# A change to a kernel

A Trainium2 kernel in raw Bass. Each change is traced through the code before it is run; then its result is given, and at the end why.

## The inputs

From the reference program:

~~~python
kernel_name = 'mk_prb_d1_jaxref_r4_7ad9c8'
~~~

The reference program's inputs, by name, type and shape:

~~~text
L0_attn_x: float32 [4, 1024, 256]
L0_attn_qkv_w: float32 [256, 768]
L0_attn_qkv_b: float32 [768]
L0_attn_rq_w: float32 [256, 64]
L0_attn_rq_b: float32 [64]
L0_attn_rkv_w: float32 [256, 128]
L0_attn_rkv_b: float32 [128]
L0_attn_rout_w: float32 [64, 256]
L0_attn_rout_b: float32 [256]
L0_attn_out_w: float32 [256, 256]
L0_attn_out_b: float32 [256]
L0_attn_gl_w: float32 [16, 1]
L0_attn_gr_w: float32 [16, 1]
L0_ffn_gate_w: float32 [64, 256]
L0_ffn_gate_bias: float32 [64]
L0_ffn_We_gate: float32 [64, 256, 128]
L0_ffn_We_up: float32 [64, 256, 128]
L0_ffn_We_down: float32 [64, 128, 256]
L0_ffn_Ws_gate: float32 [256, 128]
L0_ffn_Ws_up: float32 [256, 128]
L0_ffn_Ws_down: float32 [128, 256]
~~~

## The kernel

This version passes the check below. Parts that the changes do not touch are left out, as marked.

~~~python
from contextlib import ExitStack
import concourse.bass as bass
import concourse.mybir as mybir
from concourse.alu_op_type import AluOpType as ALU
ACT = mybir.ActivationFunctionType
AX_X = mybir.AxisListType.X
F32 = mybir.dt.float32
I32 = mybir.dt.int32
U32 = mybir.dt.uint32
BF16 = mybir.dt.bfloat16
P = 128
B, S, D = 4, 1024, 256
T = B * S
NB = T // P
BPS = S // P
DC = D // P
H, HD = 16, 16
HPC = P // HD
NPAIR = H // 2
# ... lines 20 to 25 stand in the diff
PPC = NPAIR // DC
E, F, K = 64, 128, 8
G, TG = 8, 4
EPG = E // G
SCALE = 2.5
TILES = (T * K + E * (P - 1)) // P // 4 * 4 + 4
# ... lines 32 to 36 left out
XN = 8
# ... lines 38 to 43 left out
ROWS = 4
# ... lines 45 to 47 left out
SCATTER_HALVES = 30
FILL = 3e38
EPS = 1e-5
NEG = -1e30
FLOOR = -1e20
TINY = 1e-30
def build(nc, A, out):
    with ExitStack() as ctx:
        def sb(name, shape, dt=F32):
            return ctx.enter_context(nc.sbuf_tensor(name, shape, dt))
        def ps(name, shape):
            return ctx.enter_context(nc.psum_tensor(name, shape, F32))
        def sem(name):
            return ctx.enter_context(nc.semaphore(name))
        x_all = sb("x_all", [P, NB, D])
        xT_all = sb("xT_all", [P, NB, DC, P])
# ... lines 64 to 68 left out
        wrout = sb("wrout", [P, D + H])
# ... lines 70 to 72 left out
        gateT = sb("gateT", [P, DC, E])
        bqk = sb("bqk", [P, 2 * DC])
        bv = sb("bv", [P, H, HD + 1])
        brq = sb("brq", [P, 1])
        brk = sb("brk", [P, 1])
        brv = sb("brv", [P, LD])
        bout = sb("bout", [P, D])
        gl = sb("gl", [P, HD])
        gr = sb("gr", [P, HD])
# ... lines 82 to 89 stand in the diff
        mean = sb("mean", [P, NB])
        mdif = sb("mdif", [P, NB])
        var = sb("var", [P, NB])
        std = sb("std", [P, NB])
        rstd = sb("rstd", [P, NB])
        shared_mem = sb("shared_mem", [P, 5 * NB * E])
        table = lambda n: shared_mem[:, n * NB * E:(n + 1) * NB * E].rearrange("p (t e) -> p t e", t=NB)
        ra_t, rb_t, scores_t, sc_t = (table(n) for n in (0, 1, 3, 4))
        assert RING * WE <= 3 * NB * E
# ... lines 99 to 101 left out
        gbias = sb("gbias", [P, E])
        lower = sb("lower", [P, G, G])
        before = sb("before", [P, P], BF16)
# ... lines 105 to 111 left out
        sel_b = sb("sel_b", [P, NB, E], BF16)
        per_e = sb("per_e", [P, 6, E])
        tile_no_i = sb("tile_no_i", [P, QT], I32)
        tile_no = sb("tile_no", [P, QT])
        tile_cmp = sb("tile_cmp", [P, QT, E])
        tile_e = sb("tile_e", [P, QT])
        tile_ei = sb("tile_ei", [P, QT], I32)
        expert_row = sb("expert_row", [1, QT * P], I32)
        pair_row = sb("pair_row", [1, QT * P // 2], I32)
        ends_row = sb("ends_row", [1, E], I32)
# ... lines 122 to 139 stand in the diff
        lpr = sb("lpr", [P, LH, NLAT])
        lprT = sb("lprT", [P, 2, P])
        lden = sb("lden", [P, LH])
        lrec = sb("lrec", [P, LH])
        lat = sb("lat", [P, P])
        latT = sb("latT", [P, P])
        remote_z = sb("remote_z", [P, D + H])
        remote = remote_z[:, 0:D].rearrange("p (h d) -> p h d", h=H)
        den1 = sb("den1", [P, H])
        met = sb("met", [1, 4])
        rec = sb("rec", [P, H])
        local = sb("local", [P, H, HD])
        zl = sb("zl", [P, H])
        z = sb("z", [P, H])
        tz = sb("tz", [P, H])
# ... lines 155 to 173 stand in the diff
        hs = sb("hs", [F, P])
        hsT = sb("hsT", [F, P])
        psQ = ps("psQ", [P, 512])
        psV = ps("psV", [P, 512])
        psS = ps("psS", [P, 2, 512])
        psT = ps("psT", [P, 2, 512])
        psM = ps("psM", [P, 512])
        psO = ps("psO", [P, 512])
        turn_banks = (psT[:, 0, :], psT[:, 1, :], psM[:], psO[:])
        logit_banks = (psS[:, 0, :], psS[:, 1, :], psQ[:], psV[:])
# ... lines 184 to 204 left out
        xn_out = [sem(f"xn_out{j}") for j in range(XN)]
        x_biased = sem("x_biased")
        xT_staged = sem("xT_staged")
        masks_staged = sem("masks_staged")
        pool_sums = sem("pool_sums")
        gdif_ready = sem("gdif_ready")
        pooled = sem("pooled")
# ... lines 212 to 220 stand in the diff
        hs_ready = sem("hs_ready")
        hs_kept = sem("hs_kept")
        s_ready = sem("s_ready")
        masked = sem("masked")
        probs = sem("probs")
        probs_turned = sem("probs_turned")
        prT_ready = sem("prT_ready")
        pv_pair = sem("pv_pair")
        o_kept = sem("o_kept")
# ... lines 230 to 296 left out
        def _(sp):
# ... lines 298 to 305 left out
            with nc.allow_non_contiguous_dma("biases, one value a partition"):
# ... lines 307 to 327 left out
                ):
                    sp.dma_start(dst, src).then_inc(w_in, 16)
                sp.wait_ge(wrout_cleared, 1)
                sp.dma_start(wrout[LD:LD + 1, 0:D], A["L0_attn_rout_b"].rearrange("(a d) -> a d", a=1)).then_inc(w_in, 16)
            for i in range(NB):
                sp.wait_ge(xn_staged, i + 1)
                sp.dma_start(xn_tiles[i], xn_st[:, i % XN, :]).then_inc(xn_out[i % XN], 16)
# ... lines 335 to 347 left out
            for j in range(XN):
                sp.wait_ge(xn_out[j], 16 * (NB // XN))
# ... lines 350 to 356 left out
            sp.wait_ge(probs_turned, HALF * NPAIR)
            sp.wait_ge(masked, 2 * HALF * NPAIR)
            sp.wait_ge(probs, 2 * HALF * NPAIR)
# ... lines 360 to 383 left out
        def _(pool):
            steps = 0
            def after(ins):
                nonlocal steps
                steps += 1
                ins.then_inc(pool_order, 1)
                pool.wait_ge(pool_order, steps)
            def fill(v, value, tests):
                for pattern, base, mult, op in tests:
                    after(nc.gpsimd.affine_select(out=v, in_=v, compare_op=op, fill=value, base=base,
                                                  pattern=pattern, channel_multiplier=mult))
            nc.gpsimd.memset(wrout[LD:P, :], 0.0).then_inc(wrout_cleared, 1)
            pool.wait_ge(wrout_cleared, 1)
            after(nc.gpsimd.memset(ident[:], 0.0))
            fill(ident[:], 1.0, [([[-1, P]], 0, 1, ALU.not_equal)])
            after(nc.gpsimd.memset(eps[:], EPS))
            pool.sem_inc(ident_ready, 1)
            nc.gpsimd.memset(zeros, 0.0).then_inc(zeros_ready, 1)
            after(nc.gpsimd.memset(ones[:], 1.0))
            after(nc.gpsimd.memset(before[:], 1.0))
            fill(before[:], 0.0, [([[1, P]], -1, -1, ALU.is_ge)])
            after(nc.gpsimd.memset(lower[:], 1.0))
            fill(lower[:], 0.0, [([[1, G], [-1, G]], -1, 0, ALU.is_ge)])
            after(nc.gpsimd.iota(tile_no_i[:], pattern=[[P, QT]], base=0, channel_multiplier=1))
            after(nc.gpsimd.tensor_copy(tile_no[:], tile_no_i[:]))
            after(nc.gpsimd.memset(own_head[:], HD ** -0.5))
# ... lines 410 to 427 stand in the diff
            after(nc.gpsimd.memset(lat[:], 0.0))
            after(nc.gpsimd.memset(lat[:, LD:LD + 1], 1.0))
            nc.gpsimd.memset(pooledT[:], 0.0).then_inc(consts, 1)
            pool.wait_ge(w_in, W_ALL)
            nc.gpsimd.tensor_scalar(brk[:], brk[:], float(CH), None, ALU.mult).then_inc(brk_ready, 1)
            def gate_column(dst, src, g, n):
                by_head = lambda x: x.rearrange("p (h d) -> p h d", d=HD)
                prod = by_head(gate_mul[:, 0:n * HD])
                after(nc.gpsimd.tensor_tensor(prod, by_head(src), g[:].unsqueeze(1).broadcast_to([P, n, HD]), ALU.mult))
                half = HD // 2
                while half > 1:
                    after(nc.gpsimd.tensor_tensor(prod[:, :, 0:half], prod[:, :, 0:half], prod[:, :, half:2 * half], ALU.add))
                    half //= 2
                after(nc.gpsimd.tensor_tensor(dst, prod[:, :, 0], prod[:, :, 1], ALU.add))
            after(nc.gpsimd.tensor_copy(wv[:, :, :, 0:HD].rearrange("p c h d -> p (c h) d"),
                                        wv_in.rearrange("p c (h d) -> p (c h) d", d=HD)))
# ... lines 444 to 448 left out
            with pool.Fori(0, NB // 2) as g:
                for j in range(2):
# ... lines 451 to 453 left out
                    nc.gpsimd.tensor_tensor(x_all[:, i, :], x_all[:, i, :], bout[:], ALU.add).then_inc(x_biased, 1)
# ... lines 455 to 468 left out
            def pace(half, pairs, first):
# ... lines 470 to 474 left out
                elif not first or multiplied > 0:
                    pool.wait_ge(pv_pair, pairs + multiplied)
                    pool.sem_inc(blocks_begun, 1)
            def scatter(j, g, first=False, last=False):
# ... lines 479 to 486 left out
                for k in range(K):
                    n = j * K + k
                    at = n * SCATTER_HALVES // (ROWS * K)
# ... lines 490 to 517 left out
            def gather(j, g, first=False, last=False):
# ... lines 519 to 531 left out
                for k in range(K):
                    n = j * K + k
                    if isinstance(g, int) and g == 0:
                        at = n * 3 // 4
# ... lines 536 to 559 left out
        def _(pe):
            mm = nc.tensor.matmul
# ... lines 562 to 599 left out
            def project_qk(i, nth):
                pe.wait_ge(xT_staged, i + 1)
                if nth:
                    pe.wait_ge(hs_ready, i)
                for m in range(2 * DC):
                    for c in range(DC):
                        last = mm(psQ[:, m * P:(m + 1) * P], wqk[:, c, m * P:(m + 1) * P], xTs[:, c, :],
                                  start=(c == 0), stop=(c == DC - 1))
                last.then_inc(qk_ready, 1)
            def project_v(i, nth):
                if nth > 1:
                    pe.wait_ge(acc_done, i - 1)
                if nth:
                    pe.wait_ge(v_kept, DC * i)
                    pe.wait_ge(rq_kept, i)
                for c in range(DC):
                    mm(psV[:, 0:D + H], xTs[:, c, :], wv[:, c].rearrange("p h d -> p (h d)"), start=(c == 0), stop=(c == DC - 1))
                for c in range(DC):
# ... lines 618 to 624 stand in the diff
                        last = mm(psQ[:, n * P:(n + 1) * P], w[:, c, :], xTs[:, c, :], start=(c == 0), stop=(c == DC - 1))
                last.then_inc(sh_ready, 1)
            def turn_mixed(i, live):
                pe.wait_ge(mixed_ready, i + 1)
                if live:
                    pe.wait_ge(v_kept, DC * (i + 2))
# ... lines 631 to 633 left out
                for c in range(DC):
                    last = nc.tensor.transpose(psV[:, c * P:(c + 1) * P],
                                               mixed[:].rearrange("p h d -> p (h d)")[:, c * P:(c + 1) * P], ident[:])
                last.then_inc(mixed_turned, 1)
            def out_project(i):
                pe.wait_ge(mixedT_ready, i + 1)
                pe.wait_ge(hs_kept, i + 1)
                for c in range(DC):
                    mm(psV[:, D:2 * D], mixedT[:, c, :], wout[:, c, :], start=(c == 0), stop=False)
                mm(psV[:, D:2 * D], hsT[:], wsd[:], start=False, stop=True).then_inc(out_ready, 1)
            def scores(i, p, nth):
                n = i * NPAIR + p
                c = p // PPC
                if p % PPC == 0:
                    pe.wait_ge(q_kept, DC * i + c + 1)
# ... lines 649 to 680 stand in the diff
                    pe.wait_ge(remote_kept, i)
                for c in range(DC):
                    mm(psM[:, 0:NLAT], wrkv[:, c, :], pooledT[:, c, 0, :], start=(c == 0), stop=(c == DC - 1))
                for c in range(DC):
                    last = mm(psM[:, NLAT:NLAT + LD], pooledT[:, c, :, :].rearrange("p a n -> p (a n)"), wrkv[:, c, LD:2 * LD],
                              start=(c == 0), stop=(c == DC - 1))
                last.then_inc(lat_kv, 1)
            def latent_scores(i):
                pe.wait_ge(rk_kept, 3 * i + 3)
                pe.wait_ge(rq_kept, i + 1)
                mm(psM[:, 0:LH * NLAT], rqT[:], rkz[:].rearrange("p h n -> p (h n)"), start=True, stop=True).then_inc(lat_s, 1)
            def latent_turn(i):
                pe.wait_ge(lat_p, i + 1)
                flat = lpr[:].rearrange("p h n -> p (h n)")
                for n in range(2):
                    last = nc.tensor.transpose(psM[:, n * P:(n + 1) * P], flat[:, n * P:(n + 1) * P], ident[:])
                last.then_inc(lat_turned, 1)
            def latent_values(i):
                pe.wait_ge(lprT_ready, i + 1)
                for n in range(LH // 2):
                    last = mm(psM[:, 2 * n * (LHD + 1):2 * (n + 1) * (LHD + 1)], lprT[:, n, :],
                              rv[:, 2 * n:2 * n + 2, :].rearrange("p h d -> p (h d)"), start=True, stop=True)
                last.then_inc(lat_o, 1)
            def latent_out_turn(i):
                pe.wait_ge(lat_kept, i + 1)
                nc.tensor.transpose(psM[:, 0:P], lat[:], ident[:]).then_inc(lat_oT, 1)
            def latent_project(i):
                pe.wait_ge(latT_ready, i + 1)
                mm(psM[:, D - H:2 * D], latT[:], wrout[:], start=True, stop=True).then_inc(remote_ready, 1)
            def body(i, nth, live=True, tail=True, last_tail=True, ahead=True):
# ... lines 711 to 720 stand in the diff
                        latent_out_turn(i - 1)
                    if s == 0 and tail and last_tail:
                        out_project(i - 2)
                    if s == 1 and live:
                        project_v(i, nth)
                    if s == 1 and tail:
                        latent_project(i - 1)
                    if s == 2 and live:
                        shared(i)
                    if s == 3 and live:
                        latent_kv(i, nth)
                    if s < 3 and tail:
# ... lines 733 to 738 stand in the diff
                        project_qk(i + 1, 2)
                    if s == 7 and live:
                        latent_values(i)
                    if s == 7 and tail:
                        turn_mixed(i - 1, live)
            def attention(start):
                nth = min(start, 2)
                project_qk(start, nth)
                body(start, nth, tail=False, last_tail=False)
# ... lines 748 to 750 left out
                body(start + HALF - 1, 2, ahead=False)
                body(start + HALF, 2, live=False)
# ... lines 753 to 784 left out
            def round_of(g, first, final):
# ... lines 786 to 788 left out
                for j in range(PE_ROUND):
# ... lines 790 to 794 left out
                    after = experts_of(u + j + 1) if more else None
# ... lines 796 to 813 left out
        def _(act):
            def keep_std(n):
                t = slice(n * PER, (n + 1) * PER)
                act.wait_ge(mv_done, 7 * (n + 1))
                nc.scalar.activation(std[:, t], var[:, t], ACT.Sqrt, bias=eps[:]).then_inc(std_done, 1)
            def keep_xT(m):
                act.wait_ge(xn_turned, m + 1)
                nc.scalar.copy(xT_all[:, 2 * m:2 * m + 2, :, :].rearrange("p n c t -> p (n c t)"), turn_banks[m % 4]).then_inc(xT_kept, 1)
# ... lines 822 to 826 left out
            nc.scalar.copy(gateT[:].rearrange("p c e -> p (c e)"), psM[:, 0:DC * E]).then_inc(gw_ready, 1)
# ... lines 828 to 832 left out
                    keep_xT(m)
                keep_std(n)
            for m in range(PER, NX * PER // 2):
                keep_xT(m)
# ... lines 837 to 856 stand in the diff
                    act.wait_ge(mixed_ready, i)
                nc.scalar.copy(remote_z[:], psM[:, D - H:2 * D]).then_inc(remote_kept, 1)
            def gate_tanh(i):
                act.wait_ge(z_ready, i + 1)
                nc.scalar.activation(tz[:], z[:], ACT.Tanh, scale=0.5).then_inc(tz_ready, 1)
            def keep_mixedT(i, nth):
# ... lines 863 to 865 left out
                nc.scalar.copy(mixedT[:].rearrange("p c t -> p (c t)"), psV[:, 0:D]).then_inc(mixedT_ready, 1)
            def shared_tanh(i, nth):
                act.wait_ge(sh_ready, i + 1)
                if nth:
                    act.wait_ge(hs_ready, i)
                nc.scalar.activation(tg[:], psQ[:, 0:P], ACT.Tanh, scale=0.5).then_inc(tg_ready, 1)
            act.wait_ge(ranks_kept, 1)
            def exps(i, p, nth):
                n = i * NPAIR + p
                if p >= 4 or nth:
                    act.wait_ge(probs_turned, n - 3)
                for par in range(2):
                    act.wait_ge(masked, 2 * n + par + 1)
                    nc.scalar.activation(pr[:, p % 4, par, :], sm[:, p % 4, par, :], ACT.Exp,
                                         bias=nmax[:, p % 4, par:par + 1], scale=-1.0).then_inc(probs, 1)
            def keep_prT(i, p, nth):
                n = i * NPAIR + p
# ... lines 883 to 889 stand in the diff
                    act.wait_ge(lat_turned, i)
                nc.scalar.activation(lpr[:], lneg[:], ACT.Exp, scale=-1.0).then_inc(lat_p, 1)
            def keep_lprT(i):
                act.wait_ge(lat_turned, i + 1)
                nc.scalar.copy(lprT[:].rearrange("p a t -> p (a t)"), psM[:, 0:2 * P]).then_inc(lprT_ready, 1)
            def keep_latT(i):
                act.wait_ge(lat_oT, i + 1)
                nc.scalar.copy(latT[:], psM[:, 0:P]).then_inc(latT_ready, 1)
            def keep_hs(i, nth):
                act.wait_ge(hs_ready, i + 1)
                if nth:
                    act.wait_ge(out_ready, i)
# ... lines 902 to 916 stand in the diff
                        keep_prT(i - 1, s + NPAIR - 2, nth - 1)
                    if s >= 2 and live:
# ... lines 919 to 937 stand in the diff
                    body(i, 2)
                body(start + HALF - 1, 2, ahead=False)
                body(start + HALF, 2, live=False)
            def keep_tiles(j, u, first):
# ... lines 942 to 944 left out
                nc.scalar.copy(xsT[:, j % 2].rearrange("p a c t -> p (a c t)"), psT[:, j % 2, :]).then_inc(xsT_ready, 1)
            def silu(j, u, first):
# ... lines 947 to 949 left out
                nc.scalar.activation(sgT[:, j % 2, :, :], psS[:, j % 2, :].rearrange("p (a n) -> p a n", a=2)[:, :, 0:P],
# ... lines 951 to 978 left out
            act.wait_ge(masked, 2 * HALF * NPAIR)
            act.wait_ge(pv_pair, HALF * NPAIR)
# ... lines 981 to 986 left out
        def _(dve):
            v = nc.vector
            def measure(n):
# ... lines 990 to 994 left out
                v.tensor_tensor(mean[:, t], stats[:, t, 1], stats[:, t, 4], ALU.add).then_inc(mv_done, 1)
                v.tensor_tensor(mdif[:, t], stats[:, t, 1], stats[:, t, 4], ALU.subtract).then_inc(mv_done, 1)
                v.tensor_tensor(var[:, t], stats[:, t, 2], stats[:, t, 5], ALU.add).then_inc(mv_done, 1)
                dve.wait_ge(mv_done, 7 * n + 3)
                v.tensor_scalar(mean[:, t], mean[:, t], 0.5, None, ALU.mult).then_inc(mv_done, 1)
                v.tensor_tensor(mdif[:, t], mdif[:, t], mdif[:, t], ALU.mult).then_inc(mv_done, 1)
                v.tensor_scalar(var[:, t], var[:, t], 1.0 / D, None, ALU.mult).then_inc(mv_done, 1)
                dve.wait_ge(mv_done, 7 * n + 6)
                v.scalar_tensor_tensor(var[:, t], mdif[:, t], 0.25, var[:, t], ALU.mult, ALU.add).then_inc(mv_done, 1)
            def normalise(n):
# ... lines 1005 to 1008 left out
                for i in range(n * PER, (n + 1) * PER):
                    if i >= XN:
                        dve.wait_ge(xn_turned, (i - XN) // 2 + 1)
                        dve.wait_ge(xn_out[i % XN], 16 * (i // XN))
                    v.tensor_scalar(xn_st[:, i % XN, :], x_all[:, i, :], mean[:, i:i + 1], rstd[:, i:i + 1],
                                    ALU.subtract, ALU.mult).then_inc(xn_staged, 1)
            def keep_biased(n):
                dve.wait_ge(score_ready, n + 1)
                t = slice(n * PER, (n + 1) * PER)
                v.tensor_tensor(sc_t[:, t, :], scores_t[:, t, :], gbias[:].unsqueeze(1).broadcast_to([P, PER, E]),
                                ALU.add).then_inc(scores_kept, 1)
# ... lines 1020 to 1029 left out
            for j in range(XN):
                dve.wait_ge(xn_out[j], 16 * (NB // XN))
# ... lines 1032 to 1034 left out
            def bcast(ap, n, at):
                return ap.unsqueeze(at).broadcast_to([*ap.shape[:at], n, *ap.shape[at:]])
# ... lines 1037 to 1049 left out
            while n_in > 1:
                n_in //= 2
                size = NB * G * n_in
                flat = bufs[level].rearrange("p t e -> p (t e)")
# ... lines 1054 to 1066 left out
            other, own = bcast(group, G, 2), bcast(group, G, 3)
# ... lines 1068 to 1086 left out
            flat = lambda x, n: x.rearrange("p t e -> p (t e)")[:, n * 512:(n + 1) * 512]
# ... lines 1088 to 1094 left out
            src, dst, d = ra_t, rb_t, 1
            while d < NB:
                v.tensor_copy(dst[:, 0:d, :], src[:, 0:d, :])
                then(tt(dst[:, d:, :], src[:, d:, :], src[:, 0:NB - d, :], ALU.add))
                src, dst, d = dst, (rc_t if dst is rb_t else rb_t), 2 * d
# ... lines 1100 to 1105 left out
            src, dst, d = e_a, e_b, 1
            while d < E:
                v.tensor_copy(dst[:, 0:d], src[:, 0:d])
                then(tt(dst[:, d:], src[:, d:], src[:, 0:E - d], ALU.add))
                src, dst, d = dst, (e_c if dst is e_b else e_b), 2 * d
            ends = src
            then(tt(base, ends, n_e, ALU.subtract))
            then(ts(base, base, float(P), 1.0, ALU.mult, ALU.add))
            then(ts(e_d[0:1, :], ends[0:1, :], 2.5, 0.5, ALU.add, ALU.mult))
            then(ts(e_d[0:1, :], e_d[0:1, :], ROUND, None, ALU.add))
            then(ts(ends_row[:], e_d[0:1, :], ROUND, None, ALU.subtract))
            then(tt(tile_cmp[:], bcast(ends, QT, 1), bcast(tile_no[:], E, 2), ALU.is_le))
            then(v.tensor_reduce(tile_e[:], tile_cmp[:], AX_X, ALU.add))
            ts(tile_ei[:], tile_e[:], float(E - 1), None, ALU.min).then_inc(tiles_ready, 1)
            then(tt(sc_t, sc_t, upto, ALU.add))
            then(tt(sc_t, sc_t, bcast(base, NB, 1), ALU.add))
            then(tt(sc_t, sc_t, sel_b[:], ALU.mult))
            for t in range(NB):
                last = v.max(slot8[:, t, :], sc_t[:, t, :])
            then(last)
            ts(slot_idx[:], slot8[:], 1.0, None, ALU.subtract).then_inc(slots_ready, 1)
            def slot_weights(t, n, places):
# ... lines 1128 to 1137 stand in the diff
                dve.wait_ge(xT_staged, i + 1)
                src = xTs[:].rearrange("p c (n t) -> p c n t", t=CH)
                v.tensor_reduce(pooledT[:, :, 0, bass.ds(blk * LPB, LPB)], src, AX_X, ALU.add).then_inc(pool_sums, 1)
# ... lines 1141 to 1158 stand in the diff
                dve.wait_ge(mix_steps, at)
                mix_step(v.tensor_tensor(zl[:], oa[:, :, HD], rec[:], ALU.mult), i, 3)
                at = mix_step(v.tensor_tensor(local[:], oa[:, :, 0:HD], bcast(rec[:], HD, 2), ALU.mult), i, 4)
                dve.wait_ge(mix_steps, at)
                dve.wait_ge(remote_kept, i + 1)
                v.tensor_tensor(z[:], zl[:], remote_z[:, D:D + H], ALU.add).then_inc(z_ready, 1)
                mix_step(v.tensor_tensor(dif[:], local[:], remote, ALU.subtract), i, 5)
            def mix(i):
                dve.wait_ge(tz_ready, i + 1)
                dve.wait_ge(mix_steps, i * MIX + 5)
                v.scalar_tensor_tensor(dif[:], bcast(tz[:], HD, 2), 1.0, dif[:], ALU.add, ALU.mult).then_inc(gdif_ready, 1)
# ... lines 1170 to 1187 stand in the diff
                    dve.wait_ge(lat_s, i)
                v.tensor_scalar(rqT[:], psV[:, D + H:D + H + P], brq[:], None, ALU.add).then_inc(rq_kept, 1)
            def keep_rkv(i):
                dve.wait_ge(lat_kv, i + 1)
                v.scalar_tensor_tensor(rkz[:], bcast(psM[:, 0:NLAT], LH, 1), brk[:], bcast(rk_head[:], NLAT, 2),
                                       ALU.add, ALU.mult).then_inc(rk_kept, 1)
                for par in range(2):
                    r = slice(par * NLAT, (par + 1) * NLAT)
                    v.scalar_tensor_tensor(rv[r, par::2, 0:LHD],
                                           psM[r, NLAT:NLAT + LD].rearrange("p (h d) -> p h d", h=LH)[:, par::2, :], 1.0 / CH,
                                           brv[r, :].rearrange("p (h d) -> p h d", h=LH)[:, par::2, :],
                                           ALU.mult, ALU.add).then_inc(rk_kept, 1)
            def latent_max(i, blk):
                seen = blk * -LPB + (BPS - 1) * LPB
# ... lines 1202 to 1204 left out
                v.tensor_tensor(lsm[:], psM[:, 0:LH * NLAT].rearrange("p (h n) -> p h n", h=LH), bcast(lat_wide[:, bass.ds(seen, NLAT)], LH, 1),
                                ALU.add).then_inc(lat_steps, 1)
# ... lines 1207 to 1209 left out
                v.scalar_tensor_tensor(lneg[:], bcast(lmax[:], NLAT, 2), FLOOR, lsm[:], ALU.max, ALU.subtract).then_inc(lat_neg, 1)
            def latent_out(i):
# ... lines 1212 to 1217 left out
                v.tensor_tensor(lat[:, 0:LD].rearrange("p (h d) -> p h d", h=LH), lo[:, :, 0:LHD], bcast(lrec[:], LHD, 2),
                                ALU.mult).then_inc(lat_kept, 1)
            def keep_shared(i, nth):
                dve.wait_ge(tg_ready, i + 1)
                v.scalar_tensor_tensor(sg[:], tg[:], 1.0, psQ[:, 0:P], ALU.add, ALU.mult).then_inc(sh_steps, 1)
# ... lines 1223 to 1225 left out
                v.scalar_tensor_tensor(hs[:], sg[:], 0.5, psQ[:, P:2 * P], ALU.mult, ALU.mult).then_inc(hs_ready, 1)
            def accumulate(i):
                dve.wait_ge(out_ready, i + 1)
                v.tensor_tensor(x_all[:, i, :], psV[:, D:2 * D], x_all[:, i, :], ALU.add).then_inc(acc_done, 1)
            def mask_pair(i, p, nth):
                n = i * NPAIR + p
                dve.wait_ge(s_ready, n + 1)
# ... lines 1233 to 1251 stand in the diff
                    if s == 3 and live:
# ... lines 1253 to 1260 stand in the diff
                        latent_max(i, blk)
                        if ahead:
                            pool_chunks(i + 1, next_blk, 1)
                    if s == 6 and tail:
                        mix(i - 1)
                    if s == 6 and live and ahead:
                        keep_q(i + 1, 0, 2 if nth else 1)
                    if s == 7 and live:
# ... lines 1269 to 1272 left out
            def combine(t, j, terms):
                for k in terms:
                    if k == 0:
                        dve.wait_ge(rows_landed, t + 1)
                    else:
                        dve.wait_ge(combine_steps, (K - 1) * t + k)
                    row = rows_in[:, bass.ds(j, 1), k, :].rearrange("p a d -> p (a d)")
                    ins = v.scalar_tensor_tensor(x_all[:, t, :], row, w8[:, t, k:k + 1], x_all[:, t, :], ALU.mult, ALU.add)
# ... lines 1281 to 1287 stand in the diff
                    for j in range(YS):
                        dve.wait_ge(y_out[j], 16 * (PAIRS // YS))
                    dve.wait_ge(gu_ready, PAIRS)
                body(start, 0, nth, tail=False, next_blk=1)
                body(start + 1, 1, max(nth, 1), last_tail=False, next_blk=2, combining=combining)
                with dve.Fori(start + 2, start + HALF - 1) as i:
                    body(i, i % BPS, 2, next_blk=(i + 1) % BPS, combining=combining)
                body(start + HALF - 1, BPS - 1, 2, ahead=False, combining=combining)
                body(start + HALF, None, 2, live=False)
# ... lines 1297 to 1300 left out
            def make_h(j, u, first):
# ... lines 1302 to 1304 left out
                v.tensor_tensor(hT[:, j % 2, :, :], psS[:, j % 2, :].rearrange("p (a n) -> p a n", a=2)[:, :, P:2 * P],
                                sgT[:, j % 2, :, :], ALU.mult).then_inc(h_ready, 1)
            def keep_y(j, u, turn, first):
# ... lines 1308 to 1310 left out
                v.tensor_copy(ys[:, j % YS, :, :].rearrange("p a d -> p (a d)"), (psM, psO)[j % 2][:]).then_inc(y_kept, 1)
# ... lines 1312 to 1316 left out
            def experts():
                dve.wait_ge(experts_known, 16 * QT)
                by_pair = expert_row[:].rearrange("p (u a) -> p u a", a=2)
                v.scalar_tensor_tensor(pair_row[:], by_pair[:, :, 1], float(E), by_pair[:, :, 0], ALU.mult, ALU.add).then_inc(words_ready, 1)
# ... lines 1321 to 1332 left out
            dve.wait_ge(probs, 2 * HALF * NPAIR)
            dve.wait_ge(pv_pair, HALF * NPAIR)
# ... lines 1335 to 1339 left out
            tt(w8[:], w8[:], bcast(wsum[:], K, 2), ALU.mult).then_inc(weights_kept, 1)
# ... lines 1341 to 1359 left out
~~~

## The check

Each version is built for the chip and then run in the instruction-level simulator with its race detector on. The run must end, and the outputs must be finite and agree with the reference within bounds. A version can fail by a data race, a semaphore race, a deadlock, NaN or inf, wrong values, a read of memory that it has not written, or a refusal by the build. The simulator fills memory that was never written with NaN and refuses most reads of bytes that still belong to an earlier tile.

## Change 1, to the kernel above

~~~diff
--- before.py
+++ after.py
@@ -20,6 +20,9 @@
 LD, LH = 64, 4
 LHD = LD // LH
 VA = HD + 2
+UQ = P // 2
+WIN = P + UQ
+PV = 4 * VA
 NLAT = 64
 CH = S // NLAT
 LPB = P // CH
@@ -82,8 +85,7 @@
         ident = sb("ident", [P, P])
         own_head = sb("own_head", [P, HPC])
         rk_head = sb("rk_head", [P, LH])
-        masks = sb("masks", [P, 3, 2 * P])
-        mask = sb("mask", [P, 2 * P])
+        masks = sb("masks", [P, 2, 2 * WIN])
         lat_wide = sb("lat_wide", [P, NLAT - LPB + NLAT])
         eps = sb("eps", [P, 1])
         stats = sb("stats", [P, NB, 6])
@@ -122,18 +124,23 @@
         x_out_st = sb("x_out_st", [P, 2, D])
         idx_st = sb("idx_st", [P, ROWS, K], U32)
         xTs = sb("xTs", [P, DC, P])
-        qz = sb("qz", [P, DC, HPC, P])
-        kT = sb("kT", [P, 2, DC, P])
+        qT = sb("qT", [P, DC, P])
+        qz = sb("qz", [P, DC, 2, HPC, UQ])
+        kT = sb("kT", [P, DC, 2 * P])
         va = sb("va", [P, 2, H, VA])
+        v_mid = sb("v_mid", [P, NPAIR, PV])
         oa = sb("oa", [P, H, VA])
         rqT = sb("rqT", [P, P])
         pooledT = sb("pooledT", [P, DC, 2, NLAT])
         rkz = sb("rkz", [P, LH, NLAT])
         rv = sb("rv", [P, LH, LHD + 1])
-        sm = sb("sm", [P, 4, 2, 2 * P])
+        sm_mem = sb("sm", [P, 8 * D])
         nmax = sb("nmax", [P, 4, 2])
-        pr = sb("pr", [P, 4, 2, 2 * P])
-        prT = sb("prT", [P, 2, 2, 2, P])
+        pr_mem = sb("pr", [P, 8 * D])
+        prT_mem = sb("prT", [P, 8 * P])
+        sm, pr = (m[:, 0:8 * WIN].rearrange("p (a b t) -> p a b t", a=4, b=2) for m in (sm_mem, pr_mem))
+        mask = pr_mem[:, 8 * WIN:10 * WIN]
+        prT = prT_mem[:, 0:6 * P].rearrange("p (j a t) -> p j a t", j=2, a=3)
         lsm = sb("lsm", [P, LH, NLAT])
         lmax = sb("lmax", [P, LH])
         lneg = sb("lneg", [P, LH, NLAT])
@@ -155,19 +162,18 @@
         dif = sb("dif", [P, H, HD])
         gate_rows = dif[0:E].rearrange("p h d -> p (h d)")
         mixed = sb("mixed", [P, H, HD])
-        rc_t = sm[:].rearrange("p a b (t e) -> p (a b t) e", e=E)
-        pr_mem, sm_mem = (x[:].rearrange("p a b t -> p (a b t)") for x in (pr, sm))
+        rc_t = sm_mem[:].rearrange("p (t e) -> p t e", e=E)
         wv_in = pr_mem[:, 0:2 * D].rearrange("p (c n) -> p c n", c=DC)
         bv_in = pr_mem[:, 2 * D:3 * D]
         gate_mul = pr_mem[:, 3 * D:5 * D]
         xs = pr_mem[:, 0:XS * 2 * D].rearrange("p (j a d) -> p j a d", j=XS, a=2)
         ys = sm_mem[:, 0:YS * 2 * D].rearrange("p (j a d) -> p j a d", j=YS, a=2)
         xsT = sm_mem[:, YS * 2 * D:(YS + 2) * 2 * D].rearrange("p (j a c t) -> p j a c t", j=2, a=2, c=DC)
-        sgT, hT = (prT[:].rearrange("p a b c t -> p (a b c t)")[:, n * 4 * P:(n + 1) * 4 * P].rearrange("p (j a t) -> p j a t", j=2, a=2)
+        sgT, hT = (prT_mem[:, n * 4 * P:(n + 1) * 4 * P].rearrange("p (j a t) -> p j a t", j=2, a=2)
                    for n in range(2))
         wt = [sb(f"wt{n}", [P, 2, DC, 2 * F]) for n in range(2)]
         zeros = wt[1][:].rearrange("p a c n -> p (a c n)")
-        xn_st = sm_mem.rearrange("p (j d) -> p j d", j=XN)
+        xn_st = sm_mem[:].rearrange("p (j d) -> p j d", j=XN)
         mixedT = sb("mixedT", [P, DC, P])
         tg = sb("tg", [F, P])
         sg = sb("sg", [F, P])
@@ -212,9 +218,13 @@
         qk_ready = sem("qk_ready")
         v_ready = sem("v_ready")
         sh_ready = sem("sh_ready")
+        q_staged = sem("q_staged")
         q_kept = sem("q_kept")
+        k_shifted = sem("k_shifted")
         k_kept = sem("k_kept")
         v_kept = sem("v_kept")
+        v_shifted = sem("v_shifted")
+        v_mid_kept = sem("v_mid_kept")
         rq_kept = sem("rq_kept")
         tg_ready = sem("tg_ready")
         sh_steps = sem("sh_steps")
@@ -410,18 +420,22 @@
             fill(own_head[:], 0.0, [([[-HD, HPC]], 0, 1, ALU.is_ge), ([[HD, HPC]], HD - 1, -1, ALU.is_ge)])
             after(nc.gpsimd.memset(rk_head[:], LHD ** -0.5 / CH))
             fill(rk_head[:], 0.0, [([[-LHD, LH]], 0, 1, ALU.is_ge), ([[LHD, LH]], LHD - 1, -1, ALU.is_ge)])
-            after(nc.gpsimd.memset(masks[:], 0.0))
-            by_slot = masks[:].rearrange("p n (a t) -> p n a t", a=2)
-            for n, own in ((0, 0), (1, 0), (2, 1)):
-                fill(by_slot[:, n, own, :], NEG, [([[-1, P]], -1, 1, ALU.is_ge)])
-            for n, prev in ((1, 1), (2, 0)):
-                fill(by_slot[:, n, prev, :], NEG, [([[1, P]], 0, -1, ALU.is_ge), ([[1, P]], -1, 0, ALU.is_ge)])
-            after(nc.gpsimd.memset(by_slot[:, 0, 1, :], NEG))
+            units = lambda x: x.rearrange("p (u t) -> p u t", u=2)
+            second = gate_mul[:, 0:2 * WIN]
+            for rows_of, shift in ((masks[:, 1, :], 0), (second, UQ)):
+                after(nc.gpsimd.memset(rows_of, 0.0))
+                fill(units(rows_of), NEG, [([[0, 2], [1, WIN]], shift, -1, ALU.is_ge), ([[0, 2], [-1, WIN]], P - 1 - shift, 1, ALU.is_ge)])
+                fill(units(rows_of)[:, 0, :], NEG, [([[1, WIN]], -1 - shift, 1, ALU.is_ge)])
+            after(nc.gpsimd.tensor_copy(masks[UQ:P, 1, :], second[UQ:P, :]))
+            after(nc.gpsimd.tensor_copy(masks[:, 0, :], masks[:, 1, :]))
+            after(nc.gpsimd.memset(units(masks[:, 0, :])[:, 0, 0:P], NEG))
+            after(nc.gpsimd.memset(units(masks[:, 0, :])[:, 1, 0:UQ], NEG))
             after(nc.gpsimd.memset(lat_wide[:], 0.0))
             fill(lat_wide[:], NEG, [([[-CH, 2 * NLAT - LPB]], CH * (NLAT - LPB) - CH, 1, ALU.is_ge)])
             after(nc.gpsimd.memset(va[:], 0.0))
             after(nc.gpsimd.memset(va[:, :, :, VA - 1:VA], 1.0))
-            after(nc.gpsimd.memset(kT[:, 1, :, :], 0.0))
+            after(nc.gpsimd.memset(v_mid[:], 0.0))
+            after(nc.gpsimd.memset(kT[:], 0.0))
             after(nc.gpsimd.memset(rv[:], 0.0))
             for par in range(2):
                 after(nc.gpsimd.memset(rv[par * NLAT:(par + 1) * NLAT, par::2, LHD:LHD + 1], 1.0))
@@ -618,7 +632,7 @@
                     last = mm(psV[:, D + H:D + H + P], wrq[:, c, :], xTs[:, c, :], start=(c == 0), stop=(c == DC - 1))
                 last.then_inc(v_ready, 1)
             def shared(i):
-                pe.wait_ge(q_kept, DC * (i + 1))
+                pe.wait_ge(q_staged, DC * (i + 1))
                 pe.wait_ge(k_kept, DC * (i + 1))
                 for n, w in enumerate((wsg, wsu)):
                     for c in range(DC):
@@ -649,32 +663,34 @@
                     pe.wait_ge(k_kept, DC * i + c + 1)
                 if p >= 2 or nth:
                     pe.wait_ge(masked, 2 * (n - 1))
-                for par in range(2):
-                    last = mm(psS[:, p % 2, par * 2 * P:(par + 1) * 2 * P], qz[:, c, (p % PPC) * 2 + par, :], kT[:, :, c, :],
-                              start=True, stop=True)
+                heads = slice(p % PPC * 2, p % PPC * 2 + 2)
+                for u in range(2):
+                    last = mm(psS[:, p % 2, u * WIN:(u + 1) * WIN], qz[:, c, u, heads, :].rearrange("p h t -> p (h t)"),
+                              kT[:, c, u * UQ:u * UQ + WIN], start=True, stop=True)
                 last.then_inc(s_ready, 1)
+            def out_of(p):
+                return (psO[:], psT[:, 1, :])[p // PPC][:, p % PPC * PV:(p % PPC + 1) * PV]
             def turn_probs(i, p, nth):
                 n = i * NPAIR + p
                 pe.wait_ge(probs, 2 * n + 2)
-                if p >= 2 or nth:
-                    pe.wait_ge(prT_ready, n - 1)
-                for par in range(2):
-                    for half in range(2):
-                        last = nc.tensor.transpose(psT[:, p % 2, (2 * par + half) * P:(2 * par + half + 1) * P],
-                                                   pr[:, p % 4, par, half * P:(half + 1) * P], ident[:])
+                if p >= 1 or nth:
+                    pe.wait_ge(prT_ready, n)
+                flat = pr[:, p % 4, :, :].rearrange("p u t -> p (u t)")
+                for a in range(3):
+                    last = nc.tensor.transpose(psT[:, 0, a * P:(a + 1) * P], flat[:, a * P:(a + 1) * P], ident[:])
                 last.then_inc(probs_turned, 1)
             def values(i, p, nth):
                 n = i * NPAIR + p
                 pe.wait_ge(prT_ready, n + 1)
                 if p % PPC == 0:
-                    pe.wait_ge(v_kept, DC * i + p // PPC + 1)
-                if p == 0 and nth:
-                    pe.wait_ge(o_kept, i)
-                for h in (2 * p, 2 * p + 1):
-                    for slot in range(2):
-                        last = mm(psO[:, h * VA:(h + 1) * VA], prT[:, p % 2, h % 2, slot, :], va[:, slot, h, :],
-                                  start=(slot == 0), stop=(slot == 1))
-                last.then_inc(pv_pair, 1)
+                    pe.wait_ge(v_mid_kept, DC * i + p // PPC + 1)
+                    if nth:
+                        pe.wait_ge(o_kept, DC * (i - 1) + p // PPC + 1)
+                dst = out_of(p)
+                v_of = lambda slot: va[:, slot, 2 * p:2 * p + 2, :].rearrange("p h d -> p (h d)")
+                mm(dst, prT[:, p % 2, 1, :], v_mid[:, p, :], start=True, stop=False)
+                mm(dst[:, 0:2 * VA], prT[:, p % 2, 0, :], v_of(0), start=False, stop=False)
+                mm(dst[:, 2 * VA:PV], prT[:, p % 2, 2, :], v_of(1), start=False, stop=True).then_inc(pv_pair, 1)
             def latent_kv(i, nth):
                 pe.wait_ge(pooled, i + 1)
                 if nth:
@@ -711,10 +727,6 @@
                 for s in range(NPAIR):
                     if live:
                         scores(i, s, nth)
-                    if s < 2 and tail:
-                        turn_probs(i - 1, s + NPAIR - 2, nth - 1)
-                    if s >= 2 and live:
-                        turn_probs(i, s - 2, nth)
                     if s == 7 and live:
                         latent_turn(i)
                     if s == 0 and tail:
@@ -733,6 +745,10 @@
                         values(i - 1, s + NPAIR - 3, nth - 1)
                     if s >= 3 and live:
                         values(i, s - 3, nth)
+                    if s < 2 and tail:
+                        turn_probs(i - 1, s + NPAIR - 2, nth - 1)
+                    if s >= 2 and live:
+                        turn_probs(i, s - 2, nth)
                     if s == 4 and live:
                         latent_scores(i)
                     if s == 5 and live and ahead:
@@ -837,20 +853,46 @@
                 if m % 2 == 1 and m >= NX * PER // 2 - 6:
                     keep_scores((m - NX * PER // 2 + 6) // 2)
             keep_scores(NX - 1)
-            def keep_k(i, c, nth):
+            def shift_k(i, c):
+                act.wait_ge(s_ready, NPAIR * (i - 1) + PPC * (c + 1))
+                nc.scalar.copy(kT[:, c, 0:P], kT[:, c, P:2 * P]).then_inc(k_shifted, 1)
+            def keep_qk(i, c, nth):
                 act.wait_ge(qk_ready, i + 1)
-                if c > 0:
-                    act.wait_ge(q_kept, DC * (i + 1))
-                if nth:
-                    act.wait_ge(s_ready, NPAIR * (i - 1) + PPC * (c + 1))
+                if nth:
+                    act.wait_ge(q_kept, DC * (i - 1) + c + 1)
+                nc.scalar.activation(qT[:, c, :], psQ[:, c * P:(c + 1) * P], ACT.Identity, bias=bqk[:, c:c + 1]).then_inc(q_staged, 1)
                 act.wait_ge(consts, 1)
-                nc.scalar.activation(kT[:, bass.ds(i % 2, 1), c, :].rearrange("p a t -> p (a t)"), psQ[:, (DC + c) * P:(DC + c + 1) * P], ACT.Identity,
+                if nth:
+                    act.wait_ge(k_shifted, DC * (i - 1) + c + 1)
+                nc.scalar.activation(kT[:, c, P:2 * P], psQ[:, (DC + c) * P:(DC + c + 1) * P], ACT.Identity,
                                      bias=bqk[:, DC + c:DC + c + 1]).then_inc(k_kept, 1)
-            def keep_oa(i, nth):
-                act.wait_ge(pv_pair, NPAIR * (i + 1))
+            def stage(i, nth):
+                if nth:
+                    act.wait_ge(sh_ready, i)
+                    act.wait_ge(pooled, i)
+                nc.scalar.copy(xTs[:], xT_all[:, bass.ds(i, 1), :, :].rearrange("p a c t -> p (a c) t")).then_inc(xT_staged, 1)
+            def shift_v(i, c):
+                act.wait_ge(pv_pair, NPAIR * (i - 1) + PPC * (c + 1))
+                heads = slice(c * HPC, (c + 1) * HPC)
+                nc.scalar.copy(va[:, 0, heads, :], va[:, 1, heads, :])
+                nc.scalar.copy(v_mid[UQ:P, c * PPC:(c + 1) * PPC, 2 * VA:PV],
+                               va[UQ:P, 1, heads, :].rearrange("p (n b) d -> p n (b d)", b=2)).then_inc(v_shifted, 1)
+            def keep_v_mid(i, c):
+                act.wait_ge(v_kept, DC * i + c + 1)
+                heads = slice(c * HPC, (c + 1) * HPC)
+                nc.scalar.copy(v_mid[0:UQ, c * PPC:(c + 1) * PPC, 0:2 * VA],
+                               va[0:UQ, 1, heads, :].rearrange("p (n b) d -> p n (b d)", b=2)).then_inc(v_mid_kept, 1)
+            def keep_oa(i, c, nth):
+                act.wait_ge(pv_pair, NPAIR * i + PPC * (c + 1))
                 if nth:
                     act.wait_ge(mix_steps, MIX * i)
-                nc.scalar.copy(oa[:].rearrange("p h d -> p (h d)"), psO[:, 0:H * VA]).then_inc(o_kept, 1)
+                for u in range(2):
+                    for b in range(2):
+                        r = slice(b * UQ, (b + 1) * UQ)
+                        src = (psO[:], psT[:, 1, :])[c][r, 0:PPC * PV].rearrange("p (n w) -> p n w", n=PPC)
+                        at = (2 * u + b) * VA
+                        last = nc.scalar.copy(oa[u * UQ:(u + 1) * UQ, c * HPC + b:(c + 1) * HPC:2, :], src[:, :, at:at + VA])
+                last.then_inc(o_kept, 1)
             def keep_remote(i, nth):
                 act.wait_ge(remote_ready, i + 1)
                 if nth:
@@ -883,7 +925,7 @@
                 act.wait_ge(probs_turned, n + 1)
                 if p >= 2 or nth:
                     act.wait_ge(pv_pair, n - 1)
-                nc.scalar.copy(prT[:, p % 2].rearrange("p a b t -> p (a b t)"), psT[:, p % 2, :]).then_inc(prT_ready, 1)
+                nc.scalar.copy(prT[:, p % 2].rearrange("p a t -> p (a t)"), psT[:, 0, 0:3 * P]).then_inc(prT_ready, 1)
             def latent_exp(i, nth):
                 act.wait_ge(lat_neg, i + 1)
                 if nth:
@@ -902,15 +944,19 @@
                 nc.scalar.copy(hsT[:], hs[:]).then_inc(hs_kept, 1)
             def body(i, nth, live=True, tail=True, ahead=True):
                 for s in range(NPAIR):
-                    if s == 0 and live:
-                        keep_k(i, 1, nth)
+                    if s == 0 and live and nth:
+                        shift_k(i, 1)
+                    if s == 5 and live and ahead:
+                        shift_k(i + 1, 0)
                     if s == 1 and tail:
                         keep_latT(i - 1)
                         keep_hs(i - 1, nth - 1)
                     if s == 2 and tail:
                         keep_remote(i - 1, nth - 1)
-                    if s == 3 and tail:
-                        keep_oa(i - 1, nth - 1)
+                    if s == 1 and live and nth:
+                        shift_v(i, 0)
+                    if s == 3 and live and nth:
+                        shift_v(i, 1)
                     if s == 6 and live:
                         latent_exp(i, nth)
                     if s < 2 and tail:
@@ -919,19 +965,34 @@
                         keep_prT(i, s - 2, nth)
                     if s == 7 and live:
                         keep_lprT(i)
+                    if s == 3 and live:
+                        keep_v_mid(i, 0)
+                    if s == 4 and live:
+                        keep_v_mid(i, 1)
+                        if ahead:
+                            stage(i + 1, 1)
                     if live:
                         exps(i, s, nth)
+                    if s == 3 and tail:
+                        keep_oa(i - 1, 1, nth - 1)
                     if s == 7 and tail:
                         keep_mixedT(i - 1, nth - 1)
+                    if s == 7 and live:
+                        keep_oa(i, 0, nth)
                     if s == 2 and live:
                         shared_tanh(i, nth)
                     if s == 5 and tail:
                         gate_tanh(i - 1)
+                    if s == 0 and live:
+                        keep_qk(i, 1, nth)
                     if s == 6 and live and ahead:
-                        keep_k(i + 1, 0, 2)
+                        keep_qk(i + 1, 0, 2)
             def attention(start):
                 nth = min(start, 2)
-                keep_k(start, 0, nth)
+                stage(start, nth)
+                if nth:
+                    shift_k(start, 0)
+                keep_qk(start, 0, nth)
                 body(start, nth, tail=False)
                 body(start + 1, max(nth, 1))
                 with act.Fori(start + 2, start + HALF - 1) as i:
@@ -1128,10 +1189,6 @@
                 for k in places:
                     v.scalar_tensor_tensor(small[:, n * 2 + k // 4, (k % 4) * E:(k % 4 + 1) * E], sc_t[:, t, :], slot8[:, t, k:k + 1],
                                            scores_t[:, t, :], ALU.is_equal, ALU.mult, accum_out=w8[:, t, k:k + 1])
-            def stage(i, nth):
-                if nth:
-                    dve.wait_ge(sh_ready, i)
-                v.tensor_copy(xTs[:], xT_all[:, i, :, :]).then_inc(xT_staged, 1)
             def pool_chunks(i, blk, nth):
                 if nth:
                     dve.wait_ge(lat_kv, i)
@@ -1141,18 +1198,18 @@
                 dve.wait_ge(pool_sums, i + 1)
                 v.tensor_copy(pooledT[:, :, 1, :], pooledT[:, :, 0, :]).then_inc(pooled, 1)
             def stage_mask(i, blk, nth):
-                which = (blk + BPS - 1) // BPS + blk % 2
+                which = (blk + BPS - 1) // BPS
                 if not isinstance(which, int):
                     which = dve.snap(which)
                 if nth:
                     dve.wait_ge(masked, 2 * NPAIR * i)
-                v.tensor_copy(mask[:], masks[:, bass.ds(which, 1), :].rearrange("p a t -> p (a t)")).then_inc(masks_staged, 1)
+                v.tensor_copy(mask, masks[:, bass.ds(which, 1), :].rearrange("p a t -> p (a t)")).then_inc(masks_staged, 1)
                 dve.wait_ge(masks_staged, i + 1)
             def mix_step(ins, i, n):
                 ins.then_inc(mix_steps, 1)
                 return i * MIX + n
             def mix_sums(i):
-                dve.wait_ge(o_kept, i + 1)
+                dve.wait_ge(o_kept, DC * (i + 1))
                 at = mix_step(v.tensor_scalar(den1[:], oa[:, :, VA - 1], TINY, None, ALU.max), i, 1)
                 dve.wait_ge(mix_steps, at)
                 at = mix_step(v.reciprocal(rec[:], den1[:]), i, 2)
@@ -1170,18 +1227,17 @@
                 dve.wait_ge(gdif_ready, i + 1)
                 v.scalar_tensor_tensor(mixed[:], dif[:], 0.5, remote, ALU.mult, ALU.add).then_inc(mixed_ready, 1)
             def keep_q(i, c, nth):
-                if c == 0:
-                    dve.wait_ge(k_kept, DC * i + 1)
+                dve.wait_ge(q_staged, DC * i + c + 1)
                 if nth:
                     dve.wait_ge(s_ready, NPAIR * (i - 1) + PPC * (c + 1))
-                v.scalar_tensor_tensor(qz[:, c, :, :], bcast(psQ[:, c * P:(c + 1) * P], HPC, 1), bqk[:, c:c + 1],
-                                       bcast(own_head[:], P, 2), ALU.add, ALU.mult).then_inc(q_kept, 1)
+                v.tensor_tensor(qz[:, c, :, :, :], bcast(qT[:, c, :].rearrange("p (u t) -> p u t", u=2), HPC, 2),
+                                bcast(bcast(own_head[:], UQ, 2), 2, 1), ALU.mult).then_inc(q_kept, 1)
             def keep_v(i, c, nth):
                 dve.wait_ge(v_ready, i + 1)
                 if nth:
-                    dve.wait_ge(pv_pair, NPAIR * (i - 1) + PPC * (c + 1))
+                    dve.wait_ge(v_shifted, DC * (i - 1) + c + 1)
                 heads = slice(c * HPC, (c + 1) * HPC)
-                v.tensor_tensor(va[:, bass.ds(i % 2, 1), heads, 0:HD + 1].rearrange("p a h d -> p (a h) d"), psV[:, 0:D + H].rearrange("p (h d) -> p h d", h=H)[:, heads, :],
+                v.tensor_tensor(va[:, 1, heads, 0:HD + 1], psV[:, 0:D + H].rearrange("p (h d) -> p h d", h=H)[:, heads, :],
                                 bv[:, heads, :], ALU.add).then_inc(v_kept, 1)
             def keep_rq(i, nth):
                 if nth:
@@ -1233,19 +1289,20 @@
                 if p >= 4 or nth:
                     dve.wait_ge(probs, 2 * (n - 3))
                 v.memset(met[:, p % 4:p % 4 + 1], 0.0)
-                for par in range(2):
-                    v.tensor_tensor_reduce(sm[:, p % 4, par, :], psS[:, p % 2, par * 2 * P:(par + 1) * 2 * P],
-                                           mask[:], -1.0, -FLOOR, ALU.add, ALU.min,
-                                           nmax[:, p % 4, par:par + 1]).then_inc(masked, 1)
+                for u in range(2):
+                    v.tensor_tensor_reduce(sm[:, p % 4, u, :], psS[:, p % 2, u * WIN:(u + 1) * WIN],
+                                           mask[:, u * WIN:(u + 1) * WIN], -1.0, -FLOOR, ALU.add, ALU.min,
+                                           nmax[:, p % 4, u:u + 1]).then_inc(masked, 1)
             def body(i, blk, nth, live=True, tail=True, ahead=True, last_tail=True, next_blk=None, combining=False):
                 if live:
                     stage_mask(i, blk, nth)
-                    keep_q(i, 1, nth)
                 for s in range(NPAIR):
                     if live:
                         mask_pair(i, s, nth)
                     if s == 0 and tail and last_tail:
                         accumulate(i - 2)
+                    if s == 1 and live:
+                        keep_q(i, 1, nth)
                     if s == 2 and live:
                         keep_v(i, 0, nth)
                         keep_rq(i, nth)
@@ -1253,8 +1310,6 @@
                         keep_v(i, 1, nth)
                         keep_rkv(i)
                         keep_shared(i, nth)
-                        if ahead:
-                            stage(i + 1, 1)
                     if s == 4 and tail:
                         mix_sums(i - 1)
                     if s == 5 and live:
@@ -1281,7 +1336,6 @@
                     ins.then_inc(combine_steps if k < K - 1 else combined, 1)
             def attention(start, combining):
                 nth = min(start, 2)
-                stage(start, nth)
                 pool_chunks(start, 0, nth)
                 keep_q(start, 0, nth)
                 if combining:
~~~

### Trace

1. The hunks in order.
- Constants: UQ=64, WIN=192, PV=4*VA=72 (VA=18).
- Buffers: `masks` becomes [P,2,384] and `mask` loses its own buffer.
- Buffers: `qT` and `v_mid` are new; `qz` is [P,2,2,8,64]; `kT` is [P,2,256].
- Buffers: `sm_mem`, `pr_mem` and `prT_mem` become flat, with `mask` at pr_mem columns 1536:1920.
- Aliases `rc_t`, `sgT`/`hT` and `xn_st` are re-derived from the flat memories.
- Semaphores: new `q_staged`, `k_shifted`, `v_shifted`, `v_mid_kept`.
- Pool: mask building with `second` in `gate_mul`, and memsets of `v_mid` and all of `kT`.
- PE: `shared` waits on `q_staged`; `scores` uses windows of 192; `turn_probs` makes three transposes into `psT[:,0]`; `values` makes three matmuls into `psO` or `psT[:,1]`.
- PE body: `turn_probs` moves from before to after `values`.
- ACT: `shift_k`, `keep_qk`, `stage`, `shift_v`, `keep_v_mid`, and `keep_oa` split by c, with new body places.
- DVE: `stage` is removed; the mask choice, `keep_q`, `keep_v`, `mask_pair`, the `mix_sums` wait and the place of `keep_q(i,1)` change.

2. Do the aliases fit? `pr` ends at 8*192=1536, `mask` at 1920, and the memory has 2048 columns. `second` is 384 of gate_mul's 512, columns 768 to 1152, clear of `wv_in` and `bv_in` (0 to 768). `prT` takes 768 of 1024. `sm` takes 1536 of 2048. All fit.

3. Does the window arithmetic hold? Unit 0 uses kT columns 0:192 (previous 0..127, current 0..63). Unit 1 uses 64:256 (previous 64..127, current 0..127). Two units take 384 fp32 of a 512-value bank. Transposed chunk 0 is unit 0 on the previous keys. Chunk 1 holds unit 0 on current 0..63 in its low rows and unit 1 on previous 64..127 in its high rows. Chunk 2 is unit 1 on the current keys. `v_mid[0:UQ, ..., 0:2 * VA]` comes from the current block and `v_mid[UQ:P, ..., 2 * VA:PV]` from the previous one, so each half of `dst` multiplies the right keys. `keep_oa` takes rows b*64 and columns (2u+b)*VA into head c*8+2n+b, which agrees.

4. Does accumulation hold? `mm(dst, ..., start=True, stop=False)` opens the whole 72 columns, and the two halves then add to them. A later pair's start clears the bits of the bank, but the earlier pair is complete; the Trainium skill's PSUM page says only bits are cleared, not data. Transposes go to `psT[:, 0, ...]`, another bank from `psT[:, 1, :]`.

5. Is DVE `keep_q` a legal operand set? in0 has free steps (64,0,1), in1 (0,1,0), out [2,8,64]: three free dims each. `bcast(group, G, 2)` on [P,NB,G] is an operand of the same rank in the passing code, and all three tensors lie in SBUF at partition 0, so the quadrants agree.

6. Is the xTs reuse ordered? `stage(i+1)` on ACT waits `sh_ready` i+1 (the last PE reader, `shared`) and `pooled` i+1 (the DVE reader). Both waits stand in the new `stage`, so moving it from DVE loses nothing.

7. Are va and kT shifts ordered? `keep_v(i,c)` waits `v_shifted` 2(i-1)+c+1, raised after `shift_v` reads slot 1. `shift_v` itself waits `pv_pair` 8(i-1)+4(c+1), so the old slot 0 and `v_mid` readers are finished. `keep_qk` waits `k_shifted`, and `shift_k` waits `s_ready`. For i=0 no shift is needed: `kT`, `va` and `v_mid` are memset.

8. PE queue order at step s after the move: `scores(i, s, nth)`, the special cases down to `latent_kv`, `values(i, s - 3, nth)` for s>=3, and only then `turn_probs(i, s - 2, nth)` for s>=2. The first block, i=0:
- s=0: scores(0,0).
- s=1: scores(0,1), project_v(0).
- s=2: scores(0,2), shared(0), turn_probs(0,0). `probs_turned` becomes 1.
- s=3: scores(0,3), latent_kv(0), values(0,0), then turn_probs(0,1).

9. ACT queue order for i=0, tail False:
- s=0: exps(0,0), keep_qk(0,1).
- s=1: exps(0,1).
- s=2: keep_prT(0,0) waits `probs_turned` 1 and gets it; exps(0,2); shared_tanh(0).
- s=3: shift_v is skipped as nth=0. Then `keep_prT(i, s - 2, nth)` is keep_prT(0,1), and only after it come `if s == 3 and live: keep_v_mid(i, 0)` and exps(0,3).

10. Question: can `values(0,0)` start before `keep_prT(0,1)`? Its waits are `pe.wait_ge(prT_ready, n + 1)`, value 1, met by keep_prT(0,0), and, as p % PPC == 0, `pe.wait_ge(v_mid_kept, DC * i + p // PPC + 1)`, value 1. The only increments of `v_mid_kept` are in `keep_v_mid`, and the first call is keep_v_mid(0,0) at ACT s=3, behind keep_prT(0,1).

11. keep_prT(0,1) has n=1 and does `act.wait_ge(probs_turned, n + 1)`, value 2. `probs_turned` is raised once per `turn_probs`. Its second increment is from turn_probs(0,1), at PE s=3 behind values(0,0). So PE holds at `v_mid_kept` 0 < 1 while ACT holds at `probs_turned` 1 < 2. Each needed instruction sits behind the other engine's wait, and waits on one queue are taken in program order; the PE reorder window described by the skill pulls only weight loads ahead, not a transpose past a semaphore wait.

12. Could another call release it? The two older `turn_probs` calls in the PE body are removed by the diff, and the loop re-adds them only after `values`. `v_mid_kept` is new in this diff, with one increment site. DVE's `keep_v(0,0)` at s=2 raises `v_kept`, so `v_kept` is not what is missing. Under the old order turn_probs(0,1) preceded values(0,0) and `values` waited on `v_kept`, raised by DVE, so no such cycle existed.

13. Does c=1 have the same shape? values(0,4) at PE s=7 waits `v_mid_kept` 2, raised at ACT s=4 after keep_prT(0,2), which needs turn_probs(0,2) at PE s=4. That is earlier on PE, so no cycle there. The fault is only at s=3, but in every live block.

14. Other order: `keep_oa(i,0)` at ACT s=7 waits `pv_pair` 8i+4, from values(i,3) at PE s=6, and `mix_steps` from DVE s=4. It closes. `keep_oa(i-1,1)` at s=3 waits values(i-1,7) at PE s=2, which also closes.

15. Weighing: no refusal or out-of-range access showed in the printed lines, and the layout and values are consistent. The cycle between PE values(0,0) and ACT keep_prT(0,1) depends on no timing and is met in the first attention block, so the forecast is a hang there, before any output is complete.

Verdict before the run: it deadlocks (chance of passing: 3 in 100).

### Result

The version deadlocked.

~~~text
DeadlockException: Deadlock detected!
simulate(): machine quiescent with 21 timeline(s) still parked — deadlock:
  Core 0: PE waits for ACT, ACT waits for PE.
  The program has branches, so an instruction said to be still to come may never run.
  Core 0: PE is stuck at I-2143 (Matmult, kernel.py:691): v_mid_kept (Sem147) is 0 and must be >= 1. ACT I-5013 (TensorCopy, kernel.py:883) would add 1, but comes 1 instruction after I-5011, where ACT is stuck; 15 more instructions would add to it.
  Core 0: ACT is stuck at I-5011 (TensorCopy, kernel.py:928): probs_turned (Sem156) is 1 and must be >= 2. PE I-2150 (Matmult, kernel.py:680) would add 1, but comes 6 instructions after I-2143, where PE 
~~~

## Trying a fix

Steps 10 and 11 found this fault: PE stands at `v_mid_kept` 0 < 1 in `values(0, 0)`, ACT at `probs_turned` 1 < 2 in `keep_prT(0, 1)`. The repair can raise `v_mid_kept` before that ACT wait; moving `keep_v_mid(i, 0)` forward keeps PE's new order.

~~~diff
--- before.py
+++ after.py
@@ -958,4 +958,6 @@
                     if s == 3 and live and nth:
                         shift_v(i, 1)
+                    if s == 3 and live:
+                        keep_v_mid(i, 0)
                     if s == 6 and live:
                         latent_exp(i, nth)
@@ -966,6 +968,4 @@
                     if s == 7 and live:
                         keep_lprT(i)
-                    if s == 3 and live:
-                        keep_v_mid(i, 0)
                     if s == 4 and live:
                         keep_v_mid(i, 1)
~~~

`keep_v_mid(i, 0)` now waits only for `v_kept`, raised by DVE at s=2 from `project_v` at PE s=1 and `shift_v(i, 0)` at ACT s=1, so `values(i, 0)` and then `turn_probs(i, 1)` can run. The old readers of `v_mid` are covered by the `pv_pair` wait in `shift_v`. The later steps also close when followed through. The remaining risk is a race or value fault that the early hang hid, partly in left-out lines. Chance of passing: 84 in 100.

The patched version passed the check.

The run confirms that the deadlock is gone and the outputs agree; the patched version was not run on a chip. The patch cures the fault and keeps the windows and PE's new order. It adds no order beyond the need: `keep_prT(i, 1)` already depends on `keep_v_mid(i, 0)` through `values(i, 0)` and `turn_probs(i, 1)`. Moving `turn_probs` back above `values` on PE would be another place to mend, untested and at the cost of that reordering.

## Why change 1 failed

The deciding rule, from the code and the message, is that an engine's waits are met in program order. The Trainium skill's TensorE page lets PE pull only LDWEIGHTS ahead and calls ACT strict FIFO, so a chip would hang too (not run). Before the change `values` read `va` after DVE's `v_kept`, with no ACT copy of those values between, and `turn_probs` stood ahead of it.

The trace in hindsight. Steps 8 to 11 decided it: they lay out both queues at s=3 and hold. Step 14 rests on `MIX`, whose definition is left out. The failing result settles that the build accepted the version and that the first block hangs. It does not test step 13's "in every live block", since the run stopped in block 0, though the same order repeats there in the code. The patched version passes with the operands, aliases and shift orders of steps 2 to 7 in place, as it differs only in where `keep_v_mid(i, 0)` stands.

To carry over. When a change reorders calls on one engine, or gives a consumer a new semaphore raised on another engine, write both queues out side by side for each step where the consumer runs. Check that no awaited increment stands behind a wait that only an instruction after the consumer's own wait can meet.
